# Edge phase: LayerNorm statistics of the last row group on each side moved from VectorE to ScalarE

A Trainium2 kernel in raw Bass, reviewed for correctness before it was run.

## The reference

~~~python
import numpy as np
import jax
import jax.numpy as jnp
def _softmax(x, axis=-1):
    return jax.nn.softmax(x, axis=axis)
def _gelu(x):
    return jax.nn.gelu(x, approximate=True)
def _silu(x):
    return jax.nn.silu(x)
def _sigmoid(x):
    return jax.nn.sigmoid(x)
def _layernorm(x, axis=-1, eps=1e-05):
    m = jnp.mean(x, axis=axis, keepdims=True)
    v = jnp.var(x, axis=axis, keepdims=True)
    return (x - m) / jnp.sqrt(v + eps)
def _scatter_add(tgt, idx, src, axis=0):
    return tgt.at[idx].add(src)
def _segment_sum(src, seg, n):
    return jax.ops.segment_sum(src, seg, n)
kernel_name = 'mk_gnn_preln_d1_gnn_r64_6fc7b8'
def setup_inputs(seed: int=0):
    np.random.seed(seed)
    _w = jnp.asarray
    def _rec_inputs():
        import jax
        import jax.numpy as jnp
        _gk = jax.random.key(seed)
        x = -0.0003713 + 1 * jax.random.normal(jax.random.fold_in(_gk, 1), (100000, 256), jnp.float32)
        src = jax.random.randint(jax.random.fold_in(_gk, 2), (25000,), 0, 100000, jnp.int32)
        dst = jax.random.randint(jax.random.fold_in(_gk, 3), (25000,), 0, 100000, jnp.int32)
        _o = jnp.argsort(dst, stable=True)
        src = src[_o]
        dst = dst[_o]
        return (x, src, dst)
    x, src, dst = _rec_inputs()
    def _L0_gnn_setup():
        import jax, jax.numpy as jnp
        import numpy as np
        N = 50000
        E = 12500
        F = 256
        H = 4
        D = 64
        HD = H * D
        key = jax.random.key(seed)
        ks = jax.random.split(key, 16)
        s = 0.05
        inp = {'feat': jax.random.normal(ks[0], (N, F), jnp.float32), 'src': jax.random.randint(ks[1], (E,), 0, N, dtype=jnp.int32), 'dst': jax.random.randint(ks[2], (E,), 0, N, dtype=jnp.int32), 'Wq': jax.random.normal(ks[3], (F, HD), jnp.float32) * s, 'bq': jnp.zeros((HD,), jnp.float32), 'Wk': jax.random.normal(ks[4], (F, HD), jnp.float32) * s, 'bk': jnp.zeros((HD,), jnp.float32), 'Wv': jax.random.normal(ks[5], (F, HD), jnp.float32) * s, 'bv': jnp.zeros((HD,), jnp.float32), 'Wskip': jax.random.normal(ks[6], (F, HD), jnp.float32) * s, 'bskip': jnp.zeros((HD,), jnp.float32), 'Wg': jax.random.normal(ks[7], (3 * HD, 1), jnp.float32) * s, 'bg': jnp.zeros((1,), jnp.float32), 'ln_scale': jnp.ones((HD,), jnp.float32), 'ln_bias': jnp.zeros((HD,), jnp.float32), 'prelu_alpha': jnp.asarray(0.25, jnp.float32)}
        return inp
    _L0_gnn_all = _L0_gnn_setup()
    _L0_gnn_in = {k: v for k, v in _L0_gnn_all.items() if k in ('Wq', 'bq', 'Wk', 'bk', 'Wv', 'bv', 'Wskip', 'bskip', 'Wg', 'bg', 'ln_scale', 'ln_bias', 'prelu_alpha')}
    del _L0_gnn_all
    return {'x': x, 'src': src, 'dst': dst, 'L0_gnn_Wq': _L0_gnn_in['Wq'], 'L0_gnn_bq': _L0_gnn_in['bq'], 'L0_gnn_Wk': _L0_gnn_in['Wk'], 'L0_gnn_bk': _L0_gnn_in['bk'], 'L0_gnn_Wv': _L0_gnn_in['Wv'], 'L0_gnn_bv': _L0_gnn_in['bv'], 'L0_gnn_Wskip': _L0_gnn_in['Wskip'], 'L0_gnn_bskip': _L0_gnn_in['bskip'], 'L0_gnn_Wg': _L0_gnn_in['Wg'], 'L0_gnn_bg': _L0_gnn_in['bg'], 'L0_gnn_ln_scale': _L0_gnn_in['ln_scale'], 'L0_gnn_ln_bias': _L0_gnn_in['ln_bias'], 'L0_gnn_prelu_alpha': _L0_gnn_in['prelu_alpha']}
def reference(x, src, dst, L0_gnn_Wq, L0_gnn_bq, L0_gnn_Wk, L0_gnn_bk, L0_gnn_Wv, L0_gnn_bv, L0_gnn_Wskip, L0_gnn_bskip, L0_gnn_Wg, L0_gnn_bg, L0_gnn_ln_scale, L0_gnn_ln_bias, L0_gnn_prelu_alpha):
    import jax
    import jax.numpy as jnp
    def _L0_gnn_ref(feat, src, dst, Wq, bq, Wk, bk, Wv, bv, Wskip, bskip, Wg, bg, ln_scale, ln_bias, prelu_alpha):
        import jax, jax.numpy as jnp
        import numpy as np
        N = 50000
        E = 12500
        F = 256
        H = 4
        D = 64
        HD = H * D
        n = feat.shape[0]
        q = (feat @ Wq + bq).reshape(n, H, D)
        k = (feat @ Wk + bk).reshape(n, H, D)
        v = (feat @ Wv + bv).reshape(n, H, D)
        score = jnp.einsum('ehd,ehd->eh', q[src], k[dst]) / np.sqrt(D).astype(np.float32)
        m = jax.ops.segment_max(score, dst, num_segments=n)
        a = jnp.exp(score - m[dst])
        denom = jax.ops.segment_sum(a, dst, num_segments=n)
        sa = a / denom[dst]
        agg = jax.ops.segment_sum(v[src] * sa[..., None], dst, num_segments=n)
        rst = agg.reshape(n, HD)
        skip = feat @ Wskip + bskip
        gate = jax.nn.sigmoid(jnp.concatenate([skip, rst, skip - rst], axis=-1) @ Wg + bg)
        rst = gate * skip + (1.0 - gate) * rst
        mu = rst.mean(axis=-1, keepdims=True)
        var = rst.var(axis=-1, keepdims=True)
        rst = (rst - mu) * jax.lax.rsqrt(var + 1e-05) * ln_scale + ln_bias
        return jnp.where(rst > 0, rst, prelu_alpha * rst)
    h = jnp.maximum(_layernorm(x, axis=-1), 0.0)
    x = x + _L0_gnn_ref(h, src, dst, L0_gnn_Wq, L0_gnn_bq, L0_gnn_Wk, L0_gnn_bk, L0_gnn_Wv, L0_gnn_bv, L0_gnn_Wskip, L0_gnn_bskip, L0_gnn_Wg, L0_gnn_bg, L0_gnn_ln_scale, L0_gnn_ln_bias, L0_gnn_prelu_alpha)
    return x
_drawn_inputs = setup_inputs
def setup_inputs(seed=0):
    import zlib
    import numpy as np
    out = dict(_drawn_inputs(seed))
    spreads = {'L0_gnn_bq': (0.0, 0.8),
     'L0_gnn_bk': (0.0, 0.8),
     'L0_gnn_bv': (0.0, 0.273),
     'L0_gnn_bskip': (0.0, 0.1),
     'L0_gnn_ln_scale': (1.0, 0.2),
     'L0_gnn_ln_bias': (0.0, 0.1)}
    factors = {'L0_gnn_Wq': 8.0, 'L0_gnn_Wk': 8.0}
    for name, (base, spread) in spreads.items():
        noise = np.random.default_rng([zlib.crc32(name.encode()), seed]).standard_normal(out[name].shape)
        drawn = base * np.exp(spread * noise) if base else spread * noise
        out[name] = jnp.asarray(drawn.astype(out[name].dtype))
    for name, factor in factors.items():
        out[name] = (out[name] * factor).astype(out[name].dtype)
    return out
~~~

## The kernel before

This version passed the check below.

Parts that the change does not touch are left out, as marked.

~~~python
import concourse.bass as bass
from concourse import mybir
from contextlib import ExitStack
def gnn_layer(nc, x, src, dst, w_q, b_q, w_k, b_k, w_v, b_v, w_skip, b_skip, w_gate, b_gate,
              ln_scale, ln_bias, prelu_alpha, out):
    fp32 = mybir.dt.float32
    bf16 = mybir.dt.bfloat16
    i32 = mybir.dt.int32
    ALU = mybir.AluOpType
    ACT = mybir.ActivationFunctionType
    AX = mybir.AxisListType
    P = 128
    N, F = x.shape
    C = F // P
    EPS = 1e-5
    R = 4
    ROWS = P * R
    BLOCKS = -(-N // ROWS)
    XS = 8
    US = 4
    AHEAD = 5
    FIRST_SLOT = BLOCKS % XS
    MAIN = (BLOCKS - 1 - AHEAD) // XS
    E = src.shape[0]
    H = 4
    D = F // H
    V = D + 2
    T = -(-E // P)
    G = -(-T // R)
    TP = G * R
    HALF = TP // 2
    SCORE_SCALE = float(D) ** -0.5
    BIG = 1e30
    SKIP_ROW = float(1 << 20)
    META = 2 * R + R * H
    EU = 8
    EMAIN = (G - 2) // EU
    WB = dict(q=0, k=F, v=2 * F, s=2 * F + H * (D + 1), d=2 * F + H * (D + 1) + F + 1)
    BW = WB['d'] + F + 1
# ... lines 40 to 47 left out
    with ctx:
        def sb(name, shape, dt=fp32):
            return ctx.enter_context(nc.sbuf_tensor(name, shape, dt))
        def ps(name, shape, dt=fp32):
            return ctx.enter_context(nc.psum_tensor(name, shape, dt))
        def sem(name):
            return ctx.enter_context(nc.semaphore(name))
# ... lines 55 to 122 left out
        rden = sb("rden", [P, R * H])
        ugate = sb("ugate", [P, R * H])
        logit = sb("logit", [P, R])
        eexp = sb("eexp", [P, 2, R])
        egt = sb("egt", [P, R])
        omg = sb("omg", [P, R])
        coef = sb("coef", [P, R * H])
        mix = wy[:, 0, :, 0:F]
        mixn = wy[:, 1, :, 0:F]
        mbias = sb("mbias", [P, R])
        mstats = sb("mstats", [P, R, 6])
        mmv = sb("mmv", [P, R, 2])
        mrstd = sb("mrstd", [P, R])
        xstats = sb("xstats", [P, 2, R, 6])
        xmv = sb("xmv", [P, 2, R, 2])
        var_scale = sb("var_scale", [P, R])
        xrstd = sb("xrstd", [P, 2, R])
        pool_mark = sb("pool_mark", [P, 2, EU])
        wait_mark = sb("wait_mark", [P, 1])
        sq_scr = sb("sq_scr", [P, R, F])
        ssq = sb("ssq", [P, 2, R])
        egate = sb("egate", [P, 2, R])
        root_eps = sb("root_eps", [P, 1])
        xbias = sb("xbias", [P, 2, R])
        gate2 = sb("gate2", [P, 2, R])
        yscale = sb("yscale", [P, 2, R])
        hT_ps = ps("hT_ps", [P, 2, 512])
        y_ps = ps("y_ps", [P, R, 512])
        agg_ps = ps("agg_ps", [P, 512])
        carry_ps = ps("carry_ps", [P, 512])
        ehT_ps = hT_ps[:, 0, :]
        qk_ps = y_ps[:, 0, :]
        v_ps = y_ps[:, 1, 0:H * (D + 1)]
        sk_ps = y_ps[:, 2, 0:F + 1]
        keyrow_ps = y_ps[:, 3, :]
        scoreT_ps = hT_ps[0:R * H, 1, 0:P]
# ... lines 159 to 187 left out
        NLOAD = 9 + 4 * C
# ... lines 189 to 222 left out
        e_mrstep = sem("e_mrstep")
        e_mrstd_ready = sem("e_mrstd_ready")
        e_u0 = sem("e_u0")
        e_mbias_ready = sem("e_mbias_ready")
        e_mixn_ready = sem("e_mixn_ready")
        e_u_ready = sem("e_u_ready")
        e_relu_ready = sem("e_relu_ready")
        e_prelu_ready = sem("e_prelu_ready")
        e_row_ready = sem("e_row_ready")
        e_idx_ready = sem("e_idx_ready")
        table_step = sem("table_step")
        table_ps_ready = sem("table_ps_ready")
        table_ready = sem("table_ready")
        edges_loaded = sem("edges_loaded")
        dense_written = sem("dense_written")
        e_v_ones = sem("e_v_ones")
        src_loaded = [sem(f"src_loaded{s}") for s in range(2)]
        dst_loaded = [sem(f"dst_loaded{s}") for s in range(XS)]
        scattered = [sem(f"scattered{s}") for s in range(US)]
        block = ctx.enter_context(nc.Block())
        LOOP_TURN = [None]
        def steady(engine, step, first, last):
            for k in range(first, XS):
                step(k, k)
            with engine.Fori(1, MAIN) as i:
                LOOP_TURN[0] = i
                for j in range(XS):
                    step(i * XS + j, j)
            for k in range(MAIN * XS, last):
                step(k, k % XS)
        def live(k, shift):
            return not isinstance(k, int) or 0 <= k + shift < BLOCKS
# ... lines 255 to 259 left out
        def _(sp):
            for k in range(2):
                sp.dma_start(xt[:, k, :], block_rows(x, k)).then_inc(x_loaded[k], 16)
            sp.dma_start(gate_rows[:, :, :], w_gate.rearrange("(o a f) c -> o (a f c)", o=1, a=3).to_broadcast([P, 3 * F])).then_inc(loaded, 16)
            for c in range(C):
# ... lines 265 to 267 left out
            for row, vec, n in ((bskip_bc, b_skip, F), (bq_bc, b_q, F), (bk_bc, b_k, F), (bv_bc, b_v, F), (lns_bc, ln_scale, F), (lnb_bc, ln_bias, F),
                                (alpha_bc, prelu_alpha, 1), (bgate_bc, b_gate, 1)):
                sp.dma_start(row[:, 0:n], vec.rearrange("(o f) -> o f", o=1).to_broadcast([P, n])).then_inc(loaded, 16)
            def step(k, j):
                if live(k, AHEAD):
                    if not isinstance(k, int) or k + AHEAD >= XS:
                        sp.wait_ge(pos_ready, k + AHEAD - XS + 1)
                    s = (j + AHEAD) % XS
                    sp.dma_start(xt[:, s, :], block_rows(x, k + AHEAD)).then_inc(x_loaded[s], 16)
                if live(k, -3):
                    sp.wait_ge(row_ready, k - 2)
# ... lines 279 to 290 left out
            for k in range(2, AHEAD):
                sp.dma_start(xt[:, k, :], block_rows(x, k)).then_inc(x_loaded[k], 16)
            steady(sp, step, 0, BLOCKS + 3)
            for s in range(US):
# ... lines 295 to 302 left out
                    step(i * EU + j, j)
            for g in range(EMAIN * EU, last):
                step(g, g % EU)
        def e_live(g, shift):
            return not isinstance(g, int) or 0 <= g + shift < G
        def e_past(g, shift):
            return not isinstance(g, int) or g + shift >= 0
        def e_turns(g, j, n, shift):
            if isinstance(g, int):
                return (g + shift) // n
            return LOOP_TURN[0] * (EU // n) + (j + shift) // n
        @block.gpsimd
        def _(pool):
            nc.gpsimd.memset(ones3[:, :], 1.0).then_inc(ident_ready, 1)
            nc.gpsimd.memset(nhalf[:, :], -0.5).then_inc(ident_ready, 1)
            nc.gpsimd.memset(var_scale[:, 0:R - 1], 1.0).then_inc(ident_ready, 1)
            nc.gpsimd.memset(var_scale[:, R - 1:R], 1.0 / F).then_inc(ident_ready, 1)
            nc.gpsimd.memset(root_eps[:, :], EPS ** 0.5).then_inc(ident_ready, 1)
            nc.gpsimd.memset(one4[:, :], 1.0).then_inc(ident_ready, 1)
            nc.gpsimd.memset(eps4[:, :], EPS).then_inc(ident_ready, 1)
            nc.gpsimd.memset(ident[:, :], 0.0).then_inc(ident_ready, 1)
            nc.gpsimd.memset(last_row[:, :], 0.0).then_inc(ident_ready, 1)
            nc.gpsimd.memset(nat_i[:, 0, :], 0).then_inc(ident_ready, 1)
            nc.gpsimd.memset(nat_i[:, 1, :], N).then_inc(ident_ready, 1)
            nc.gpsimd.memset(nat_i[:, 2, :], N + 1).then_inc(ident_ready, 1)
            pool.wait_ge(ident_ready, 12)
            nc.gpsimd.affine_select(out=ident[:, :], in_=ident[:, :], compare_op=ALU.not_equal, fill=1.0, base=0,
                                    pattern=[[-1, P]], channel_multiplier=1).then_inc(ident_ready, 1)
            nc.gpsimd.affine_select(out=last_row[:, :], in_=last_row[:, :], compare_op=ALU.not_equal, fill=1.0, base=-(P - 1),
                                    pattern=[[0, P]], channel_multiplier=1).then_inc(ident_ready, 1)
            pool.wait_ge(ident_ready, 14)
            nc.gpsimd.memset(key_cols[:, 0:1], -1.0).then_inc(table_step, 1)
            last_node = pool.to_reg(N - 1)
            def x_rstd(k, b):
                if not isinstance(k, int) or k >= 2:
                    pool.wait_ge(xn_ready, k - 1)
                pool.wait_ge(xmv_ready, k + 1)
                pool.wait_ge(xrow_ready, 2 * k + 2)
                nc.gpsimd.tensor_tensor(xrstd[:, b, :], xmv[:, b, :, 1], var_scale[:, :], ALU.mult).then_inc(xvar_ready, 1)
                pool.wait_ge(xvar_ready, 2 * k + 1)
                nc.gpsimd.tensor_tensor(xrstd[:, b, :], xrstd[:, b, :], eps4[:, 0:R], ALU.add).then_inc(xvar_ready, 1)
                pool.wait_ge(xvar_ready, 2 * k + 2)
                nc.gpsimd.tensor_tensor(xrstd[:, b, :], xrstd[:, b, :], nhalf[:, 0:R], ALU.pow).then_inc(xrstd_ready, 1)
            def y_scale(k, b):
                pool.wait_ge(egate_ready, 2 * k + 2)
                nc.gpsimd.tensor_tensor(yscale[:, b, :], gate2[:, b, :], ssq[:, b, :], ALU.add).then_inc(gstep, 1)
                pool.wait_ge(gstep, k + 1)
                nc.gpsimd.tensor_tensor(yscale[:, b, :], yscale[:, b, :], nhalf[:, 0:R], ALU.pow).then_inc(yscale_ready, 1)
            def step(k, j):
                if live(k, -1):
                    y_scale(k - 1, (j - 1) % 2)
                if live(k, 3):
                    x_rstd(k + 3, (j + 1) % 2)
                if isinstance(k, int) and k == BLOCKS - 4:
                    gather_first(0, 0)
                if isinstance(k, int) and k == BLOCKS - 3:
# ... lines 359 to 363 left out
            def gather_first(g, j):
                if e_past(g, -EU):
                    pool.wait_ge(scattered[j % US], 16 * R * (e_turns(g, j, US, -EU) + 1))
                pool.wait_ge(table_ready, 1)
                if isinstance(g, int):
                    nc.gpsimd.tensor_copy(idx_b[:, j % EU, :], rows_idx[:, g, :]).then_inc(e_idx_ready, 1)
                else:
                    nc.gpsimd.tensor_copy(idx_b[:, j % EU, :], rows_idx[:, bass.ds(g, 1), :].rearrange("p a b -> p (a b)")).then_inc(e_idx_ready, 1)
                pool.wait_ge(e_idx_ready, g + 1)
                if e_past(g, -2):
                    pool.wait_ge(e_xn_ready, R * (g - 1))
                if e_past(g, -XS):
                    pool.wait_ge(e_prelu_ready, g - XS + 1)
                else:
                    pool.wait_ge(pos_ready, BLOCKS - XS + g + 1)
                nc.gpsimd.tensor_tensor(pool_mark[:, 0, j % EU:j % EU + 1], one4[:, 0:1], one4[:, 0:1], ALU.add)
                gather_tiles(g, j, 0, R // 2)
            def gather_tiles(g, j, first, last):
                for r in range(first, last):
                    nc.gpsimd.indirect_dma_start(
                        out=xsrc[:, j % 2, r * F:(r + 1) * F], out_offset=None, in_=x[:, :],
                        in_offset=bass.IndirectOffsetOnAxis(ap=idx_b[:, j % EU, r:r + 1], axis=0),
                        bounds_check=last_node, oob_is_err=True).then_inc(src_loaded[j % 2], 16)
                    nc.gpsimd.indirect_dma_start(
                        out=xt[:, (j + FIRST_SLOT) % XS, r * F:(r + 1) * F], out_offset=None, in_=x[:, :],
                        in_offset=bass.IndirectOffsetOnAxis(ap=idx_b[:, j % EU, R + r:R + r + 1], axis=0),
                        bounds_check=last_node, oob_is_err=True).then_inc(dst_loaded[j % XS], 16)
            def edge_rstd(g, b):
                pool.wait_ge(e_mv_ready, g + 1)
                nc.gpsimd.tensor_tensor(erstd[:, b, :], emv[:, b, :, 1], eps4[:, :], ALU.add).then_inc(e_rstep, 1)
                pool.wait_ge(e_rstep, g + 1)
                nc.gpsimd.tensor_tensor(erstd[:, b, :], erstd[:, b, :], nhalf[:, :], ALU.pow).then_inc(e_rstd_ready, 1)
            x_rstd(0, 0)
            x_rstd(1, 1)
            x_rstd(2, 0)
            steady(pool, step, 0, BLOCKS + 2)
            def e_step(g, j):
                if e_live(g, 2):
                    gather_first(g + 2, j + 2)
                if e_live(g, 1):
                    edge_rstd(g + 1, (j + 1) % 2)
                if e_live(g, 2):
                    gather_tiles(g + 2, j + 2, R // 2, R)
                if e_live(g, -3):
                    pool.wait_ge(e_mmv_ready, g - 2)
                    nc.gpsimd.tensor_tensor(mrstd[:, :], mmv[:, :, 1], eps4[:, 0:R], ALU.add).then_inc(e_mrstep, 1)
                    pool.wait_ge(e_mrstep, g - 2)
                    nc.gpsimd.tensor_tensor(mrstd[:, :], mrstd[:, :], nhalf[:, 0:R], ALU.pow).then_inc(e_mrstd_ready, 1)
                if e_live(g, -4):
                    s = (j - 4) % US
                    if isinstance(g, int) and g == 4:
                        pool.wait_ge(dense_written, 1)
                    pool.wait_ge(e_row_ready, g - 3)
                    nc.gpsimd.tensor_tensor(pool_mark[:, 1, j % EU:j % EU + 1], one4[:, 0:1], one4[:, 0:1], ALU.add)
                    for r in range(R):
# ... lines 419 to 424 left out
            for s in range(US):
                pool.wait_ge(scattered[s], 16 * R * (G // US + (s < G % US)))
        @block.vector
        def _(dve):
# ... lines 429 to 433 left out
            def x_stats(k, j):
                b = j % 2
                dve.wait_ge(x_loaded[j % XS], 16 * (turns(k, j, XS, 0) + 1))
                for r in range(R - 1):
                    last = nc.vector.bn_stats(xstats[:, b, r, :], xt[:, j % XS, r * F:(r + 1) * F])
                last.then_inc(xstats_ready, 1)
                dve.wait_ge(xstats_ready, k + 1)
                nc.vector.memset(wait_mark[:, :], 0.0)
                for r in range(R - 1):
                    last = nc.vector.bn_aggr(xmv[:, b, r, :], xstats[:, b, r, :])
                last.then_inc(xmv_ready, 1)
            def x_bias(k, j):
                b = j % 2
                dve.wait_ge(xrstd_ready, k + 1)
                if not isinstance(k, int) or k >= 2:
                    dve.wait_ge(xn_ready, k - 1)
                nc.vector.scalar_tensor_tensor(out=xbias[:, b, :], in0=xmv[:, b, :, 0], scalar=-1.0, in1=xrstd[:, b, :],
                                               op0=ALU.mult, op1=ALU.mult).then_inc(xbias_ready, 1)
            def edge_stats(g, j):
                b = j % 2
                dve.wait_ge(src_loaded[j % 2], 16 * R * (e_turns(g, j, 2, 0) + 1))
                dve.wait_ge(dst_loaded[j % XS], 16 * R * (e_turns(g, j, XS, 0) + 1))
                for r in range(R):
                    nc.vector.bn_stats(estats[:, b, r, :], xsrc[:, j % 2, r * F:(r + 1) * F])
                for r in range(R):
                    last = nc.vector.bn_stats(estats[:, b, R + r, :], xt[:, (j + FIRST_SLOT) % XS, r * F:(r + 1) * F])
                last.then_inc(e_stats_ready, 1)
                dve.wait_ge(e_stats_ready, g + 1)
                nc.vector.memset(wait_mark[:, :], 0.0)
                for r in range(2 * R):
                    last = nc.vector.bn_aggr(emv[:, b, r, :], estats[:, b, r, :])
                last.then_inc(e_mv_ready, 1)
            def edge_bias(g, j):
                b = j % 2
                dve.wait_ge(e_rstd_ready, g + 1)
                nc.vector.scalar_tensor_tensor(out=ebias[:, b, :], in0=emv[:, b, :, 0], scalar=-1.0, in1=erstd[:, b, :],
                                               op0=ALU.mult, op1=ALU.mult).then_inc(e_xbias_ready, 1)
            def step(k, j):
                if live(k, 3):
                    x_stats(k + 3, j + 3)
                if live(k, 0):
                    for half in range(2):
                        dve.wait_ge(ysq_ready, 4 * k + 2 * half + 2)
                        sl = slice(2 * half, 2 * half + 2)
                        nc.vector.tensor_tensor(wy[:, j % 2, sl, :], y_ps[:, sl, 0:F + 1],
                                                lns_bc[:, None, :].to_broadcast([P, 2, F + 1]), ALU.mult).then_inc(yscaled, 1)
                if live(k, -3):
                    s = (j - 3) % US
                    dve.wait_ge(neg_ready, k - 2)
                    dve.wait_ge(pos_ready, k - 2)
                    nc.vector.scalar_tensor_tensor(out=ut[:, s, :], in0=neg[:, (j - 3) % 2, :], scalar=negalpha_bc[:, 0:1],
                                                   in1=pos[:, (j - 3) % 2, :], op0=ALU.mult, op1=ALU.add).then_inc(row_ready, 1)
                if live(k, 3):
                    x_bias(k + 3, j + 3)
                if live(k, -1):
# ... lines 489 to 499 left out
                    nc.vector.scalar_tensor_tensor(out=pos[:, (j - 1) % 2, :], in0=ut[:, s, :], scalar=0.0,
                                                   in1=xt[:, (j - 1) % XS, :], op0=ALU.max, op1=ALU.add).then_inc(pos_ready, 1)
                if isinstance(k, int) and k == BLOCKS:
                    edge_stats(0, 0)
                if isinstance(k, int) and k == BLOCKS + 1:
                    edge_bias(0, 0)
            def split_bias(lo, hi):
# ... lines 507 to 516 left out
                nc.vector.scalar_tensor_tensor(out=bias3[:, lo:hi], in0=part[:, 2, :], scalar=ident[0:3, 2:3],
                                               in1=sel, op0=ALU.mult, op1=ALU.add).then_inc(setup_done, 1)
            x_stats(0, 0)
            x_stats(1, 1)
            dve.wait_ge(loaded, 16 * NLOAD)
            dve.wait_ge(ident_ready, 14)
            chain(nc.vector.memset(lns_bc[:, F:F + 1], 1.0))
            chain(nc.vector.tensor_tensor(g13_bc[:, :], gate_rows[:, 0, :], gate_rows[:, 2, :], ALU.add))
# ... lines 525 to 549 left out
            SRC, DST, DSTROW, OUTROW, EQNEXT = range(5)
# ... lines 551 to 591 left out
            chain(nc.vector.tensor_tensor(meta[:, :, R:2 * R], key_g, last_key, ALU.not_equal))
            nc.vector.tensor_scalar(meta[:, :, R:2 * R], meta[:, :, R:2 * R], -BIG, None, ALU.mult).then_inc(table_ready, 1)
            dve.wait_ge(table_ready, 1)
            steady(dve, step, 0, BLOCKS + 3)
# ... lines 596 to 598 left out
            def edge_score(g, j):
# ... lines 600 to 602 left out
                q, k = qk_ring[:, j % 2, :, 0:F], qk_ring[:, j % 2, :, F:2 * F]
                nc.vector.tensor_tensor(q, q, k, ALU.mult).then_inc(e_prod_ready, 1)
                dve.wait_ge(e_prod_ready, g + 1)
                nc.vector.tensor_reduce(score[:, j % 2, :].rearrange("p (r h) -> p r h", h=H), q.rearrange("p r (h d) -> p r h d", h=H),
                                        AX.X, ALU.add).then_inc(e_score_ready, 1)
            def edge_scan(g, j):
                dve.wait_ge(e_scoreT_ready, g + 1)
                nc.vector.tensor_scalar(seg_mask[:, 1:P + 1], eqT_ps, 1.0, BIG, ALU.subtract, ALU.mult).then_inc(e_scan, 1)
                dve.wait_ge(e_scan, 2 * g + 1)
                nc.vector.tensor_tensor_scan(run_max[:, :], seg_mask[:, 0:P], scoreT_ps, -BIG, ALU.add, ALU.max).then_inc(e_scan, 1)
                dve.wait_ge(e_scan, 2 * g + 2)
                nc.vector.tensor_tensor_scan(seg_maxT[0:R * H, ::-1], seg_mask[:, P:0:-1], run_max[:, ::-1], -BIG,
                                             ALU.add, ALU.max).then_inc(e_tmax_ready, 1)
            def edge_tile_max(g, j):
                dve.wait_ge(e_tmax_ps_ready, g + 1)
# ... lines 618 to 623 left out
            def edge_max(g, j, r):
                dve.wait_ge(e_cmax_ps_ready, R * g + r + 1)
                if r == 0:
                    dve.wait_ge(e_tmax_ready, 2 * g + 2)
                nc.vector.tensor_tensor(carry_max[:, r, :], cmax_ps, meta_b[:, j % 2, R + r:R + r + 1].to_broadcast([P, H]), ALU.add).then_inc(e_cmax_ready, 1)
                dve.wait_ge(e_cmax_ready, R * g + r + 1)
                nc.vector.tensor_tensor(maxes[:, j % 2, r, :], tile_max[:, r * H:(r + 1) * H], carry_max[:, r, :],
# ... lines 631 to 639 left out
            def edge_values(g, j):
# ... lines 641 to 644 left out
                nc.vector.tensor_tensor(vals[:, :, :].rearrange("p r (h v) -> p (r h) v", h=H), v_ring[:, j % 4, :, :],
                                        aw[:, j % 2, 0, :].unsqueeze(2).to_broadcast([P, R * H, V]), ALU.mult).then_inc(e_vals_ready, 1)
            def edge_aggregate(g, j, r):
                dve.wait_ge(e_agg_ps_ready, R * g + r + 1)
                dve.wait_ge(e_carried, R * g + r + 1)
                nc.vector.tensor_tensor(state[:, j % 2, r, :], agg_ps[:, 0:H * V], carried[:, :], ALU.add).then_inc(e_state_ready, 1)
            def edge_logit(g, j):
                st = state[:, j % 2, :, :].rearrange("p r (h v) -> p (r h) v", h=H)
                dve.wait_ge(e_state_ready, R * g + R)
                nc.vector.reciprocal(rden[:, :], st[:, :, 0]).then_inc(e_gstep, 1)
                dve.wait_ge(e_gstep, 6 * g + 1)
                nc.vector.tensor_tensor(ugate[:, :], st[:, :, V - 1], rden[:, :], ALU.mult).then_inc(e_gstep, 1)
                dve.wait_ge(e_gstep, 6 * g + 2)
                nc.vector.reduce_sum(logit[:, :], ugate[:, :].rearrange("p (r h) -> p r h", h=H), AX.X).then_inc(e_gstep, 1)
                dve.wait_ge(e_gstep, 6 * g + 3)
                nc.vector.tensor_tensor(logit[:, :], logit[:, :], sk_ring[:, j % 4, :, F], ALU.add).then_inc(e_logit_ready, 1)
            def edge_coefficients(g, j):
                dve.wait_ge(e_eexp_ready, g + 1)
                nc.vector.tensor_scalar(egt[:, :], eexp[:, j % 2, :], 1.0, None, ALU.add).then_inc(e_gstep, 1)
                dve.wait_ge(e_gstep, 6 * g + 4)
                nc.vector.reciprocal(egt[:, :], egt[:, :]).then_inc(e_gstep, 1)
                dve.wait_ge(e_gstep, 6 * g + 5)
                nc.vector.tensor_scalar(omg[:, :], egt[:, :], -1.0, 1.0, ALU.mult, ALU.add).then_inc(e_gstep, 1)
                dve.wait_ge(e_gstep, 6 * g + 6)
                nc.vector.tensor_tensor(coef[:, :].rearrange("p (r h) -> p r h", h=H), rden[:, :].rearrange("p (r h) -> p r h", h=H),
                                        omg[:, :].unsqueeze(2).to_broadcast([P, R, H]), ALU.mult).then_inc(e_mix, 1)
            def edge_mix(g, j):
                st = state[:, j % 2, :, :].rearrange("p r (h v) -> p (r h) v", h=H)
# ... lines 673 to 675 left out
                nc.vector.tensor_tensor(mix.rearrange("p r (h d) -> p r h d", h=H),
                                        st[:, :, 1:D + 1].rearrange("p (r h) d -> p r h d", h=H),
                                        coef[:, :].rearrange("p (r h) -> p r h", h=H).unsqueeze(3).to_broadcast([P, R, H, D]),
                                        ALU.mult).then_inc(e_mix, 1)
                dve.wait_ge(e_mix, 4 * g + 2)
                for r in range(R):
# ... lines 682 to 694 left out
            def edge_mix_bias(g, j):
                dve.wait_ge(e_mrstd_ready, g + 1)
                nc.vector.scalar_tensor_tensor(out=mbias[:, :], in0=mmv[:, :, 0], scalar=-1.0, in1=mrstd[:, :],
                                               op0=ALU.mult, op1=ALU.mult).then_inc(e_mbias_ready, 1)
            def edge_ln_scale(g, j):
                dve.wait_ge(e_mixn_ready, g + 1)
                nc.vector.tensor_tensor(mixn, mixn, lns_bc[:, None, 0:F].to_broadcast([P, R, F]), ALU.mult).then_inc(e_u0, 1)
            def edge_ln_bias(g, j):
                s = j % US
# ... lines 704 to 706 left out
                if e_past(g, -US):
                    dve.wait_ge(scattered[s], 16 * R * e_turns(g, j, US, 0))
                nc.vector.tensor_tensor(ut[:, s, :].rearrange("p (r f) -> p r f", r=R), mixn,
                                        lnb_bc[:, None, :].to_broadcast([P, R, F]), ALU.add).then_inc(e_u_ready, 1)
            def edge_positive(g, j):
                s = j % US
                dve.wait_ge(e_u_ready, g + 1)
                nc.vector.scalar_tensor_tensor(out=pos[:, j % 2, :], in0=ut[:, s, :], scalar=0.0,
                                               in1=xt[:, (j + FIRST_SLOT) % XS, :], op0=ALU.max, op1=ALU.add).then_inc(e_prelu_ready, 1)
            def edge_row(g, j):
                dve.wait_ge(e_relu_ready, g + 1)
                dve.wait_ge(e_prelu_ready, g + 1)
                nc.vector.scalar_tensor_tensor(out=ut[:, j % US, :], in0=neg[:, j % 2, :], scalar=negalpha_bc[:, 0:1],
                                               in1=pos[:, j % 2, :], op0=ALU.mult, op1=ALU.add).then_inc(e_row_ready, 1)
            def e_step(g, j):
                if e_live(g, -1):
# ... lines 723 to 772 left out
        def _(act):
            act.wait_ge(ident_ready, 14)
            def x_norm(k, j):
                b = j % 2
# ... lines 777 to 783 left out
            def row_stats(k, j):
                b, row = j % 2, xt[:, j % XS, (R - 1) * F:R * F]
                act.wait_ge(x_loaded[j % XS], 16 * (turns(k, j, XS, 0) + 1))
                nc.scalar.activation(vals[:, 2 * b, 0:F], row, ACT.Identity, scale=1.0 / F,
                                     accum_out=xmv[:, b, R - 1, 0:1]).then_inc(xrow_ready, 1)
                act.wait_ge(xrow_ready, 2 * k + 1)
                nc.scalar.activation(vals[:, 2 * b + 1, 0:F], row, ACT.Square, scale=-1.0, bias=xmv[:, b, R - 1, 0:1],
                                     accum_out=xmv[:, b, R - 1, 1:2]).then_inc(xrow_ready, 1)
            def relu_transposed(k, b):
                if not isinstance(k, int) or k >= 2:
# ... lines 794 to 797 left out
            def step(k, j):
                if live(k, 3):
                    row_stats(k + 3, j + 3)
                if live(k, -1):
                    b = (j - 1) % 2
                    act.wait_ge(yscaled, 2 * k)
                    nc.scalar.activation(egate[:, b, :], wy[:, b, :, F], ACT.Exp, scale=-1.0).then_inc(egate_ready, 1)
                    act.wait_ge(egate_ready, 2 * k - 1)
                    nc.scalar.activation(gate2[:, b, :], egate[:, b, :], ACT.Square, scale=EPS ** 0.5,
                                         bias=root_eps[:, 0:1]).then_inc(egate_ready, 1)
                if live(k, 1):
                    relu_transposed(k + 1, (j + 1) % 2)
                if live(k, 2):
                    x_norm(k + 2, j + 2)
                if live(k, 0):
                    for r in range(R):
                        if r == 0 and (not isinstance(k, int) or k >= 2):
                            act.wait_ge(gstep, k - 1)
                        if r % 2 == 0:
                            act.wait_ge(y_ready, 2 * k + r // 2 + 1)
                        nc.scalar.activation(sq_scr[:, r, :], y_ps[:, r, 0:F], ACT.Square, scale=F ** -0.5,
                                             accum_out=ssq[:, j % 2, r:r + 1]).then_inc(ysq_ready, 1)
                if live(k, -2):
                    act.wait_ge(u_ready, k - 1)
                    if not isinstance(k, int) or k >= 4:
                        act.wait_ge(row_ready, k - 3)
                    nc.scalar.activation(neg[:, j % 2, :], ut[:, (j - 2) % US, :], ACT.Relu, scale=-1.0).then_inc(neg_ready, 1)
            row_stats(0, 0)
            row_stats(1, 1)
            x_norm(0, 0)
            row_stats(2, 2)
            x_norm(1, 1)
            relu_transposed(0, 0)
            steady(act, step, 0, BLOCKS + 2)
            def edge_norm(g, j, r):
                b = j % 2
                act.wait_ge(e_xbias_ready, g + 1)
                if e_past(g, -1):
                    act.wait_ge(e_hTps_ready, R * (g - 1) + r + 1)
                for side, rows in enumerate((xsrc[:, j % 2, :], xt[:, (j + FIRST_SLOT) % XS, :])):
                    c = side * R + r
                    last = nc.scalar.activation(xn[:, side, r * F:(r + 1) * F], rows[:, r * F:(r + 1) * F], ACT.Identity,
                                                bias=ebias[:, b, c:c + 1], scale=erstd[:, b, c:c + 1])
                last.then_inc(e_xn_ready, 1)
            def edge_relu(t, b):
                act.wait_ge(e_hTps_ready, t + 1)
                nc.scalar.activation(hT[:, b, 0:512], ehT_ps, ACT.Relu).then_inc(e_hT_ready, 1)
            def rescale_carried(g, j, r):
                act.wait_ge(e_agg_ps_ready, R * g + r + 1)
                act.wait_ge(e_aw_ready, g + 1)
# ... lines 848 to 851 left out
            def e_step(g, j):
                for r in range(R):
# ... lines 854 to 865 left out
                    if e_live(g, 0):
                        act.wait_ge(e_vsk_ps_ready, t + 1)
                        if r == 0 and e_past(g, -4):
                            act.wait_ge(e_vals_ready, g - 3)
                            act.wait_ge(e_mmv_ready, g - 3)
                        nc.scalar.copy(v_ring[:, j % 4, r * H:(r + 1) * H, 1:V], v_ps.rearrange("p (h v) -> p h v", h=H)).then_inc(e_vsk_copied, 1)
                        nc.scalar.copy(sk_ring[:, j % 4, r, :], sk_ps).then_inc(e_vsk_copied, 1)
                    if r in (1, 2) and e_live(g, -2):
                        rescale_carried(g - 2, j - 2, r - 1)
                    if r == 0 and e_live(g, -2):
                        act.wait_ge(e_expo_ready, g - 1)
                        nc.scalar.activation(aw[:, j % 2, :, :], expo[:, :, :], ACT.Exp, scale=SCORE_SCALE).then_inc(e_aw_ready, 1)
                    if r == 0 and e_live(g, -3):
                        act.wait_ge(e_logit_ready, g - 2)
                        nc.scalar.activation(eexp[:, (j - 3) % 2, :], logit[:, :], ACT.Exp, scale=-1.0).then_inc(e_eexp_ready, 1)
                    if r == 2 and e_live(g, 1):
                        edge_norm(g + 1, j + 1, 0)
                        edge_norm(g + 1, j + 1, 1)
                    if r == 2 and e_live(g, -4):
                        act.wait_ge(e_u_ready, g - 3)
                        if e_past(g, -6):
                            act.wait_ge(e_row_ready, g - 5)
                        u = ut[:, (j - 4) % US, :]
                        nc.scalar.activation(neg[:, j % 2, :], u, ACT.Relu, scale=-1.0).then_inc(e_relu_ready, 1)
                    if r == 3 and e_live(g, 1):
                        edge_norm(g + 1, j + 1, 2)
                        edge_norm(g + 1, j + 1, 3)
                    if r == 1 and e_live(g, -4):
                        act.wait_ge(e_mbias_ready, g - 3)
                        if e_past(g, -5):
                            act.wait_ge(e_u_ready, g - 4)
                        for q in range(R):
                            last = nc.scalar.activation(mixn[:, q, :], mix[:, q, :], ACT.Identity,
                                                        bias=mbias[:, q:q + 1], scale=mrstd[:, q:q + 1])
                        last.then_inc(e_mixn_ready, 1)
                    if r == 3 and e_live(g, -2):
                        rescale_carried(g - 2, j - 2, 3)
            for r in range(R):
                edge_norm(0, 0, r)
            edge_relu(0, 0)
            e_steady(act, e_step, 0, G + 4)
        @block.tensor
        def _(pe):
            pe.wait_ge(ident_ready, 14)
            def transposes(k, b):
                pe.wait_ge(xn_ready, k + 1)
                for half in range(2):
                    if not isinstance(k, int) or k >= 1:
                        pe.wait_ge(hT_ready, 2 * (k - 1) + half + 1)
                    for q in range(4):
                        c = 4 * half + q
                        last = nc.tensor.transpose(hT_ps[:, half, q * P:(q + 1) * P], xn[:, b, c * P:(c + 1) * P], ident[:, :])
                    last.then_inc(hTps_ready, 1)
# ... lines 919 to 1029 left out
_NAMES = ['x', 'src', 'dst', 'L0_gnn_Wq', 'L0_gnn_bq', 'L0_gnn_Wk', 'L0_gnn_bk', 'L0_gnn_Wv', 'L0_gnn_bv',
          'L0_gnn_Wskip', 'L0_gnn_bskip', 'L0_gnn_Wg', 'L0_gnn_bg', 'L0_gnn_ln_scale', 'L0_gnn_ln_bias',
          'L0_gnn_prelu_alpha']
def kernel(**inputs):
# ... lines 1034 to 1038 left out
    for name in _NAMES:
# ... lines 1040 to 1043 left out
        args.append(nc.dram_tensor(f"in_{name}", a.shape, mybir.dt.from_np(a.dtype), kind="ExternalInput").ap())
    shape = inputs['x'].shape
    args.append(nc.dram_tensor("out_rows", shape, mybir.dt.float32, kind="ExternalOutput").ap())
# ... lines 1047 to 1050 left out
~~~

## The change

The edge phase normalises four source and four destination row groups per step, and VectorE carried the statistics of all eight. This version leaves three groups per side on VectorE and computes the fourth on ScalarE, with one Identity pass for the mean and one Square pass for the summed squared deviations, as the dense phase already does. GpSimd scales the two sums by 1/F through a widened `var_scale` before adding epsilon and taking the power. A new semaphore `e_rows_ready` carries the ScalarE results, and the dense phase's `sq_scr` serves as scratch.

~~~diff
--- before.py
+++ after.py
@@ -134,13 +134,14 @@
         mmv = sb("mmv", [P, R, 2])
         mrstd = sb("mrstd", [P, R])
         xstats = sb("xstats", [P, 2, R, 6])
         xmv = sb("xmv", [P, 2, R, 2])
-        var_scale = sb("var_scale", [P, R])
+        var_scale = sb("var_scale", [P, 2 * R])
         xrstd = sb("xrstd", [P, 2, R])
         pool_mark = sb("pool_mark", [P, 2, EU])
         wait_mark = sb("wait_mark", [P, 1])
         sq_scr = sb("sq_scr", [P, R, F])
+        erow_scr = sq_scr
         ssq = sb("ssq", [P, 2, R])
         egate = sb("egate", [P, 2, R])
         root_eps = sb("root_eps", [P, 1])
         xbias = sb("xbias", [P, 2, R])
@@ -234,9 +235,9 @@
         table_ps_ready = sem("table_ps_ready")
         table_ready = sem("table_ready")
         edges_loaded = sem("edges_loaded")
         dense_written = sem("dense_written")
-        e_v_ones = sem("e_v_ones")
+        e_rows_ready = sem("e_rows_ready")
         src_loaded = [sem(f"src_loaded{s}") for s in range(2)]
         dst_loaded = [sem(f"dst_loaded{s}") for s in range(XS)]
         scattered = [sem(f"scattered{s}") for s in range(US)]
         block = ctx.enter_context(nc.Block())
@@ -314,10 +315,11 @@
         @block.gpsimd
         def _(pool):
             nc.gpsimd.memset(ones3[:, :], 1.0).then_inc(ident_ready, 1)
             nc.gpsimd.memset(nhalf[:, :], -0.5).then_inc(ident_ready, 1)
-            nc.gpsimd.memset(var_scale[:, 0:R - 1], 1.0).then_inc(ident_ready, 1)
-            nc.gpsimd.memset(var_scale[:, R - 1:R], 1.0 / F).then_inc(ident_ready, 1)
+            nc.gpsimd.memset(var_scale[:, :], 1.0).then_inc(ident_ready, 1)
+            pool.wait_ge(ident_ready, 3)
+            nc.gpsimd.memset(var_scale[:, R - 1::R], 1.0 / F).then_inc(ident_ready, 1)
             nc.gpsimd.memset(root_eps[:, :], EPS ** 0.5).then_inc(ident_ready, 1)
             nc.gpsimd.memset(one4[:, :], 1.0).then_inc(ident_ready, 1)
             nc.gpsimd.memset(eps4[:, :], EPS).then_inc(ident_ready, 1)
             nc.gpsimd.memset(ident[:, :], 0.0).then_inc(ident_ready, 1)
@@ -337,9 +339,9 @@
                 if not isinstance(k, int) or k >= 2:
                     pool.wait_ge(xn_ready, k - 1)
                 pool.wait_ge(xmv_ready, k + 1)
                 pool.wait_ge(xrow_ready, 2 * k + 2)
-                nc.gpsimd.tensor_tensor(xrstd[:, b, :], xmv[:, b, :, 1], var_scale[:, :], ALU.mult).then_inc(xvar_ready, 1)
+                nc.gpsimd.tensor_tensor(xrstd[:, b, :], xmv[:, b, :, 1], var_scale[:, 0:R], ALU.mult).then_inc(xvar_ready, 1)
                 pool.wait_ge(xvar_ready, 2 * k + 1)
                 nc.gpsimd.tensor_tensor(xrstd[:, b, :], xrstd[:, b, :], eps4[:, 0:R], ALU.add).then_inc(xvar_ready, 1)
                 pool.wait_ge(xvar_ready, 2 * k + 2)
                 nc.gpsimd.tensor_tensor(xrstd[:, b, :], xrstd[:, b, :], nhalf[:, 0:R], ALU.pow).then_inc(xrstd_ready, 1)
@@ -389,10 +391,13 @@
                         in_offset=bass.IndirectOffsetOnAxis(ap=idx_b[:, j % EU, R + r:R + r + 1], axis=0),
                         bounds_check=last_node, oob_is_err=True).then_inc(dst_loaded[j % XS], 16)
             def edge_rstd(g, b):
                 pool.wait_ge(e_mv_ready, g + 1)
-                nc.gpsimd.tensor_tensor(erstd[:, b, :], emv[:, b, :, 1], eps4[:, :], ALU.add).then_inc(e_rstep, 1)
-                pool.wait_ge(e_rstep, g + 1)
+                pool.wait_ge(e_rows_ready, 2 * g + 2)
+                nc.gpsimd.tensor_tensor(erstd[:, b, :], emv[:, b, :, 1], var_scale[:, :], ALU.mult).then_inc(e_rstep, 1)
+                pool.wait_ge(e_rstep, 2 * g + 1)
+                nc.gpsimd.tensor_tensor(erstd[:, b, :], erstd[:, b, :], eps4[:, :], ALU.add).then_inc(e_rstep, 1)
+                pool.wait_ge(e_rstep, 2 * g + 2)
                 nc.gpsimd.tensor_tensor(erstd[:, b, :], erstd[:, b, :], nhalf[:, :], ALU.pow).then_inc(e_rstd_ready, 1)
             x_rstd(0, 0)
             x_rstd(1, 1)
             x_rstd(2, 0)
@@ -452,17 +457,18 @@
             def edge_stats(g, j):
                 b = j % 2
                 dve.wait_ge(src_loaded[j % 2], 16 * R * (e_turns(g, j, 2, 0) + 1))
                 dve.wait_ge(dst_loaded[j % XS], 16 * R * (e_turns(g, j, XS, 0) + 1))
-                for r in range(R):
+                for r in range(R - 1):
                     nc.vector.bn_stats(estats[:, b, r, :], xsrc[:, j % 2, r * F:(r + 1) * F])
-                for r in range(R):
+                for r in range(R - 1):
                     last = nc.vector.bn_stats(estats[:, b, R + r, :], xt[:, (j + FIRST_SLOT) % XS, r * F:(r + 1) * F])
                 last.then_inc(e_stats_ready, 1)
                 dve.wait_ge(e_stats_ready, g + 1)
                 nc.vector.memset(wait_mark[:, :], 0.0)
                 for r in range(2 * R):
-                    last = nc.vector.bn_aggr(emv[:, b, r, :], estats[:, b, r, :])
+                    if r % R < R - 1:
+                        last = nc.vector.bn_aggr(emv[:, b, r, :], estats[:, b, r, :])
                 last.then_inc(e_mv_ready, 1)
             def edge_bias(g, j):
                 b = j % 2
                 dve.wait_ge(e_rstd_ready, g + 1)
@@ -828,8 +834,21 @@
             row_stats(2, 2)
             x_norm(1, 1)
             relu_transposed(0, 0)
             steady(act, step, 0, BLOCKS + 2)
+            def edge_row_stats(g, j):
+                b = j % 2
+                act.wait_ge(src_loaded[j % 2], 16 * R * (e_turns(g, j, 2, 0) + 1))
+                act.wait_ge(dst_loaded[(j + 0) % XS], 16 * R * (e_turns(g, j, XS, 0) + 1))
+                sides = ((R - 1, xsrc[:, j % 2, (R - 1) * F:R * F]), (2 * R - 1, xt[:, (j + FIRST_SLOT) % XS, (R - 1) * F:R * F]))
+                for n, (c, row) in enumerate(sides):
+                    last = nc.scalar.activation(erow_scr[:, n, :], row, ACT.Identity, scale=1.0 / F, accum_out=emv[:, b, c, 0:1])
+                last.then_inc(e_rows_ready, 1)
+                act.wait_ge(e_rows_ready, 2 * g + 1)
+                for n, (c, row) in enumerate(sides):
+                    last = nc.scalar.activation(erow_scr[:, 2 + n, :], row, ACT.Square, scale=-1.0, bias=emv[:, b, c, 0:1],
+                                                accum_out=emv[:, b, c, 1:2])
+                last.then_inc(e_rows_ready, 1)
             def edge_norm(g, j, r):
                 b = j % 2
                 act.wait_ge(e_xbias_ready, g + 1)
                 if e_past(g, -1):
@@ -877,8 +896,10 @@
                         nc.scalar.activation(aw[:, j % 2, :, :], expo[:, :, :], ACT.Exp, scale=SCORE_SCALE).then_inc(e_aw_ready, 1)
                     if r == 0 and e_live(g, -3):
                         act.wait_ge(e_logit_ready, g - 2)
                         nc.scalar.activation(eexp[:, (j - 3) % 2, :], logit[:, :], ACT.Exp, scale=-1.0).then_inc(e_eexp_ready, 1)
+                    if r == 0 and e_live(g, 1):
+                        edge_row_stats(g + 1, j + 1)
                     if r == 2 and e_live(g, 1):
                         edge_norm(g + 1, j + 1, 0)
                         edge_norm(g + 1, j + 1, 1)
                     if r == 2 and e_live(g, -4):
@@ -899,8 +920,9 @@
                                                         bias=mbias[:, q:q + 1], scale=mrstd[:, q:q + 1])
                         last.then_inc(e_mixn_ready, 1)
                     if r == 3 and e_live(g, -2):
                         rescale_carried(g - 2, j - 2, 3)
+            edge_row_stats(0, 0)
             for r in range(R):
                 edge_norm(0, 0, r)
             edge_relu(0, 0)
             e_steady(act, e_step, 0, G + 4)
~~~

## The check

The check is the build for the chip, then a run in the instruction-level simulator with its race detector on. The run must end, and the outputs must be finite and agree with the reference within bounds. The ways it can end:

A. it passes
B. a data race: two accesses to the same memory (SBUF, PSUM or DRAM) that nothing orders, a PSUM bank conflict among them
C. a semaphore race: a wait that different increments can meet, or an increment or clear that is not ordered with a wait and can change what the wait sees
D. deadlock or hang: instructions wait on each other for ever, whether the build finds the cycle, the simulator stops, or the run times out
E. NaN or inf turns up in an output or on the way
F. wrong values: finite, but they differ from the reference by more than the check allows
G. a read of memory that was never written or still holds another tile's data, or an access out of bounds
H. the build refuses the kernel: no space, an operand or instruction that the hardware rules do not allow, or a check of the builder such as low-precision accumulation
I. the chip stops the program with an error

## The review, before the run

Sizes: N=100000 gives BLOCKS=196 and FIRST_SLOT=4. E=25000 gives T=196, G=49 and EMAIN=5. The loop covers g=8..39, so `e_live(g, 1)` holds throughout it.

**Setup.** `ident_ready` still counts 12 memsets plus 2 selects. Only three increments precede `pool.wait_ge(ident_ready, 3)`, so nothing else can meet that wait. It orders the full memset before the strided one. `R - 1::R` over 8 columns gives 3 and 7, matching `R - 1` and `2 * R - 1`. `x_rstd` takes columns 0:R, the old values.

**emv coverage.** VectorE aggregates columns 0,1,2,4,5,6 and ScalarE writes 3 and 7. The unwritten `estats` entries are never read.

**emv ordering.**
- The Square pass reads its bias after `act.wait_ge(e_rows_ready, 2 * g + 1)`.
- GpSimd waits for `e_mv_ready` and `2 * g + 2`.
- `edge_bias` is ordered after the ScalarE writes through `e_rstd_ready`.
- Reuse at g+2 is safe. ScalarE has already run `edge_norm(g)`, which waited on `e_xbias_ready`, so the reads by `edge_rstd(g)` and `edge_bias(g)` are over.

**e_rstep.** There are two increments per g, waited at 2g+1 and 2g+2. Each in-place step on `erstd` is ordered.

**Inputs.** The new `src_loaded` and `dst_loaded` waits copy those in `edge_stats`. With j+1=8 in the loop, `e_turns` gives 4·i+4 for two slots and i+1 for eight, both right. The gather for g+2 waits `e_xn_ready` at R·(g+1). ScalarE reaches that count after its statistics for g, so `xsrc` is not overwritten early. The `xt` slot is held until `e_prelu_ready`, later still.

**Scratch.** The four writes per g go to four separate rows of `sq_scr`. The next g rewrites rows 0 and 1 after the wait for 2g+1, and rows 2 and 3 after the wait for 2g+3. The last dense writes are covered by `act.wait_ge(yscaled, 2 * k)` at k=BLOCKS.

**Start.** `edge_rstd(0)` now needs ScalarE to finish dense step BLOCKS+1. That step needs `u_ready`=196 and `row_ready`=194. VectorE supplies both in step BLOCKS, before `edge_bias(0, 0)` in step BLOCKS+1. No cycle.

**Gather progress.** When ScalarE reaches r=0 of step g, it has passed `edge_norm(g)`, so GpSimd has passed `edge_rstd(g)`. For g of 1 or more, the rest of gather g+1 is issued directly after that; gather 1 is issued earlier, in the dense phase. No cycle.

**Numerics.** The Identity pass at scale 1/F sums to the mean. The Square pass of (mean − x) sums to F·var, which the 1/F column corrects. This is the two-pass form the dense phase uses.

**Least trusted place.** `edge_bias(g+1)` now depends on ScalarE's r=0 work in step g, behind the waits `e_expo_ready` g−1 and `e_logit_ready` g−2. VectorE must therefore produce the exponent inputs of g−2 and the logit of g−3 before it blocks on that bias. Its `e_step` order is not shown.

The existing offsets suggest it does. All four `rescale_carried` calls for g−2 fall in ScalarE step g, so logit g−3 can close VectorE step g−1. The bias is first needed at r=2. GpSimd's `gather_first(g+2)` already tied that bias to `edge_norm(g, 3)`, so the added reach on ScalarE is short.

A smaller doubt is the deleted `e_v_ones`. No shown line uses it, but a leftover use in a hidden line would stop the build.

Chances: A 77%, B 5%, C 2%, D 9%, E 1%, F 2%, G 1%, H 3%, I 0%.

Forecast: A

## The result

The version passed the check.

## Which parts matter

Each of these was run through the same check:

- the change without its part at lines 318 to 341 (from `nc.gpsimd.memset(var_scale[:, 0:R - 1], 1.0).then_inc(ident_ready, 1)`) of the kernel before: was refused by the build ("AssertionError: tensor_tensor free size mismatch: AP[0] has 4 elements per partition, AP[2] has 8 elements per partition /   line 1068, in kernel: gnn_layer(nc, *args) /   line 315, in gnn_layer: @block.gpsimd")
- the change without its part at lines 393 to 458 (from `nc.gpsimd.tensor_tensor(erstd[:, b, :], emv[:, b, :, 1], eps4[:, :], A`) of the kernel before: failed with a data race ("RaceCondition: Single-core race (core 0) / READ(emv) without proper synchronization with prior op WRITE(emv) which is Activation instruction #2943, but this READ is only synchronized with Activation instructions through #2938. / Prior Instruction I-6993 : ACT Activation wait:S[e_rows_ready]>=1 out=[dt.float32@sq_scr_set+512:[[1024, 128], [1, 256]], dt.float32@emv_set+7:[[32, 128], [1, 1]]] in=[dt.float32@xsrc_set+768:[[2048, 128], [1, 256]], dt.float32@emv_set+6:[[32, 128], [1, 1]], -1, 0] func=ActivationFunctionType.Square ")

## Why

**emv, now written by two engines.** VectorE writes columns 0, 1, 2, 4, 5 and 6 under `if r % R < R - 1:`, and ScalarE writes 3 and 7. GpSimd reads all eight variances, so it needs both producers. The line that adds the second is `pool.wait_ge(e_rows_ready, 2 * g + 2)`.

The run without the part at lines 393 to 458 decides this place. With that wait gone, the old `edge_rstd` back and the two `bn_stats` loops of `edge_stats` back at `range(R)` (the new `bn_aggr` condition lies after line 458 and stayed), the race detector stopped on a read of `emv`. The printed writer can be counted out:
- It waits `S[e_rows_ready]>=1`, which is 2·g+1 at g=0.
- It reads `xsrc` at 768, row group R−1 of slot 0.
- It takes its bias from `emv` at 6 and accumulates into `emv` at 7.

That is the Square pass for column 3, source side, of trip 0. Element 7 is a variance. `edge_bias` reads only even elements, so the unordered reader is most likely `edge_rstd`; the quoted message does not show the reader's line. A wait for 2·g+1 in `edge_rstd` would cover only the means and should leave the same read open (not run).

**The bias inside ScalarE.** The Square pass uses the mean that the Identity pass has just accumulated. `act.wait_ge(e_rows_ready, 2 * g + 1)` orders the two. No run removes this wait.

**var_scale.** It now has 2R columns, with 1/F at 3 and 7 through `var_scale[:, R - 1::R]`. `x_rstd` therefore had to narrow its operand to `var_scale[:, 0:R]`. The run without lines 318 to 341 shows what happens otherwise: the build refused 4 against 8 elements per partition. The build stopped there, so that run says nothing about `pool.wait_ge(ident_ready, 3)`, which orders the full memset before the strided one. Leaving column 7 at 1.0 would make one destination group's variance F times too large (not run).

**e_rstep.** One increment per trip became two, with waits at 2g+1 and 2g+2. The add and the power, both in place on `erstd`, are each ordered after the step before. Keeping the old `g + 1` would let later trips pass the wait too early (not run).

**Gathered rows.** ScalarE now reads `xsrc` and `xt` earlier, so it needs its own waits. They ask for the full 16·R per turn, as `edge_stats` does. The gather for g+2 waits for `e_xn_ready` at R·(g+1). The four tiles of one slot are thus all counted before the next turn's DMAs are issued. The statistics of g are finished by then, because `edge_norm(g)` waits for `e_xbias_ready`, which follows `e_rows_ready` at 2g+2 through GpSimd and VectorE.

**Scratch.** `erow_scr` is `sq_scr`. The dense writes are closed by the `yscaled` wait at k=BLOCKS. Within the edge phase each trip uses four separate rows, and the `2 * g + 1` waits of successive trips order their reuse.

**Progress.** ScalarE calls `edge_row_stats(g + 1, j + 1)` at r=0 of step g. `edge_norm(g + 1, ...)` first needs the result at r=2. For g of 1 or more, GpSimd supplies the tiles of g+1 in its step g−1. The pass shows that the order closes for this shape.

The evidence does not test the scratch rows, the `ident_ready` wait or the input waits one by one. The order of VectorE's `e_step` is not printed, so the progress argument on that side rests on the pass.

## On a chip

The pass does not show whether the move relieves VectorE or how much time it saves; nothing shown measures that. The GpSimd steps on `erstd` and `var_scale` are each separated by a semaphore wait in the code, which is the condition the Trainium skill's GPSIMD Engine Reference sets for reading what a preceding Pool instruction wrote on another core. Each of these steps covers the same partitions as the one before it, so each core meets its own writes and that case does not arise here; no chip run is shown.

## The review in hindsight

The forecast was right. The step that decided it was the check of `emv`: which columns each engine writes, and that "GpSimd waits for `e_mv_ready` and `2 * g + 2`". The run without lines 393 to 458 raced on exactly that buffer, so the review was looking at the line that carries the change.

Its note that `x_rstd` "takes columns 0:R, the old values" is the other half: without that part the build refused the operand sizes.

The place it trusted least, the longer dependence of `edge_bias(g+1)` on ScalarE's r=0 work, was argued from "The existing offsets suggest it does". That is weaker than a proof, and the review said that VectorE's order was not in view. The pass closes it for this shape. The doubt over a leftover use of `e_v_ones` is closed too, since the build went through.

## What to carry to other kernels

When part of a buffer's production moves to a second engine, every reader that takes in the moved part must be ordered after that engine as well, by its own wait or, as `edge_bias` is here, through a step that has one; the run without it raced on `emv`. When a shared constant tile is widened for a new user, every old user that takes the full slice must be narrowed; the run without that was refused over 4 against 8 elements. When a step gains an extra increment per trip, recount every wait on that semaphore.
